# Order in which the layer-0 preparation blocks are issued, in a fused four-layer graph-network kernel

A Trainium2 kernel in Tile, reviewed for correctness before it was run.

## The reference

~~~python
import numpy as np
import jax
import jax.numpy as jnp
def _softmax(x, axis=-1):
    return jax.nn.softmax(x, axis=axis)
def _gelu(x):
    return jax.nn.gelu(x, approximate=True)
def _silu(x):
    return jax.nn.silu(x)
def _sigmoid(x):
    return jax.nn.sigmoid(x)
def _layernorm(x, axis=-1, eps=1e-5):
    m = jnp.mean(x, axis=axis, keepdims=True)
    v = jnp.var(x, axis=axis, keepdims=True)
    return (x - m) / jnp.sqrt(v + eps)
def _scatter_add(tgt, idx, src, axis=0):
    return tgt.at[idx].add(src)
def _segment_sum(src, seg, n):
    return jax.ops.segment_sum(src, seg, n)
kernel_name = 'mk_adj_preln_d4_adj_64_f27973'
def setup_inputs(seed: int = 0):
    np.random.seed(seed)
    _w = jnp.asarray
    def _rec_inputs():
        import jax
        import jax.numpy as jnp
        _gk = jax.random.key(seed)
        x = -0.000929 + 1 * jax.random.normal(jax.random.fold_in(_gk, 1), (4096, 64), jnp.float32)
        _a = jax.random.bernoulli(jax.random.fold_in(_gk, 2), 0.00195312, (4096, 4096))
        _a = jnp.logical_or(_a, jnp.swapaxes(_a, -1, -2))
        _a = jnp.logical_or(_a, jnp.eye(4096, dtype=bool))
        _af = _a.astype(jnp.float32)
        _af = _af * jax.random.uniform(jax.random.fold_in(_gk, 3), (4096, 4096), jnp.float32, 0.05, 1)
        adj = _af
        return x, adj
    x, adj = _rec_inputs()
    def _L0_gnn_setup():
        import jax, jax.numpy as jnp
        import numpy as np
        N = 16384
        IN_DIM = 64
        OUT_DIM = 64
        key = jax.random.key(seed)
        k1, k2, k3, k4 = jax.random.split(key, 4)
        x = jax.random.normal(k1, (N, IN_DIM), dtype=jnp.float32)
        adj = jax.random.uniform(k2, (N, N), dtype=jnp.float32)
        bound = 1.0 / np.sqrt(IN_DIM)
        W = jax.random.uniform(k3, (OUT_DIM, IN_DIM), dtype=jnp.float32, minval=-bound, maxval=bound)
        b = jax.random.uniform(k4, (OUT_DIM,), dtype=jnp.float32, minval=-bound, maxval=bound)
        return {'x': x, 'adj': adj, 'W': W, 'b': b}
    _L0_gnn_all = _L0_gnn_setup()
    _L0_gnn_in = {k: v for k, v in _L0_gnn_all.items() if k in ('W', 'b', )}
    del _L0_gnn_all
    def _L1_gnn_setup():
        import jax, jax.numpy as jnp
        import numpy as np
        import math
        N = 12288
        D = 64
        SCALE0 = math.log(10.0)
        def lorentz_linear(x, W, b, scale):
            h = x @ W.T + b
            time = jax.nn.sigmoid(h[:, :1]) * jnp.exp(scale) + 1.1
            xn = h[:, 1:]
            sq = jnp.clip(jnp.sum(xn * xn, axis=-1, keepdims=True), 1e-08, None)
            s = (time * time - 1.0) / sq
            return jnp.concatenate([time, xn * jnp.sqrt(s)], axis=-1)
        key = jax.random.key(seed)
        ks = jax.random.split(key, 8)
        stdv = 1.0 / math.sqrt(D)
        x = jax.random.normal(ks[0], (N, D), dtype=jnp.float32)
        adj = (jax.random.uniform(ks[1], (N, N)) < 0.002).astype(jnp.float32)
        W = jax.random.uniform(ks[2], (D, D), minval=-stdv, maxval=stdv, dtype=jnp.float32)
        Wq = jax.random.uniform(ks[3], (D, D), minval=-stdv, maxval=stdv, dtype=jnp.float32)
        Wk = jax.random.uniform(ks[4], (D, D), minval=-stdv, maxval=stdv, dtype=jnp.float32)
        z = jnp.zeros((D,), dtype=jnp.float32)
        sc = jnp.asarray(SCALE0, dtype=jnp.float32)
        return {'x': x, 'adj': adj, 'W': W, 'b': z, 'scale': sc, 'Wq': Wq, 'bq': z, 'scale_q': sc, 'Wk': Wk, 'bk': z, 'scale_k': sc, 'att_bias': jnp.asarray(20.0, dtype=jnp.float32), 'att_scale': jnp.asarray(math.sqrt(D), dtype=jnp.float32)}
    _L1_gnn_all = _L1_gnn_setup()
    _L1_gnn_in = {k: v for k, v in _L1_gnn_all.items() if k in ('W', 'b', 'scale', 'Wq', 'bq', 'scale_q', 'Wk', 'bk', 'scale_k', 'att_bias', 'att_scale', )}
    del _L1_gnn_all
    def _L2_gnn_setup():
        import jax, jax.numpy as jnp
        import numpy as np
        CURV = 1.0
        MIN_NORM = 1e-15
        TANH_CLIP = 1.0 - 1e-05
        def _mobius_add(x, y, c):
            x2 = jnp.sum(x * x, axis=-1, keepdims=True)
            y2 = jnp.sum(y * y, axis=-1, keepdims=True)
            xy = jnp.sum(x * y, axis=-1, keepdims=True)
            num = (1.0 + 2.0 * c * xy + c * y2) * x + (1.0 - c * x2) * y
            den = 1.0 + 2.0 * c * xy + c ** 2 * x2 * y2
            return num / jnp.maximum(den, MIN_NORM)
        def _logmap(x, y, c):
            sub = _mobius_add(-x, y, c)
            sub_norm = jnp.maximum(jnp.linalg.norm(sub, axis=-1, keepdims=True), MIN_NORM)
            x2 = jnp.sum(x * x, axis=-1, keepdims=True)
            lam_x = 2.0 / jnp.maximum(1.0 - c * x2, MIN_NORM)
            sqrt_c = jnp.sqrt(c)
            arg = jnp.clip(sqrt_c * sub_norm, 0.0, TANH_CLIP)
            return 2.0 / (sqrt_c * lam_x) * jnp.arctanh(arg) * sub / sub_norm
        def _expmap(x, v, c):
            v_norm = jnp.maximum(jnp.linalg.norm(v, axis=-1, keepdims=True), MIN_NORM)
            x2 = jnp.sum(x * x, axis=-1, keepdims=True)
            lam_x = 2.0 / jnp.maximum(1.0 - c * x2, MIN_NORM)
            sqrt_c = jnp.sqrt(c)
            second = jnp.tanh(sqrt_c * lam_x * v_norm / 2.0) * v / (sqrt_c * v_norm)
            return _mobius_add(x, second, c)
        key = jax.random.key(seed)
        k1, k2, k3 = jax.random.split(key, 3)
        N, C_IN, C_OUT = (1536, 64, 64)
        x = jax.random.normal(k1, (N, C_IN), dtype=jnp.float32) * 0.03
        adj = (jax.random.uniform(k2, (N, N)) < 0.02).astype(jnp.float32)
        bound = 1.0 / np.sqrt(C_IN)
        weight = jax.random.uniform(k3, (C_IN, C_OUT), dtype=jnp.float32, minval=-bound, maxval=bound)
        bias = jnp.zeros((C_OUT,), dtype=jnp.float32)
        return {'x': x, 'adj': adj, 'weight': weight, 'bias': bias}
    _L2_gnn_all = _L2_gnn_setup()
    _L2_gnn_in = {k: v for k, v in _L2_gnn_all.items() if k in ('weight', 'bias', )}
    del _L2_gnn_all
    def _L3_gnn_setup():
        import jax, jax.numpy as jnp
        import numpy as np
        N, D_IN, D_OUT = (8192, 64, 64)
        MAX_NEIGH = 100
        DECAY = 0.5
        key = jax.random.key(seed)
        k1, k2, k3, k4 = jax.random.split(key, 4)
        stdv = 1.0 / np.sqrt(D_OUT)
        inputs = {'input': jax.random.normal(k1, (N, D_IN), dtype=jnp.float32), 'adj': jax.random.randint(k2, (N, N), 0, 2).astype(jnp.float32), 'weight': jax.random.uniform(k3, (D_IN, D_OUT), minval=-stdv, maxval=stdv, dtype=jnp.float32), 'bias': jax.random.uniform(k4, (D_OUT,), minval=-stdv, maxval=stdv, dtype=jnp.float32)}
        return inputs
    _L3_gnn_all = _L3_gnn_setup()
    _L3_gnn_in = {k: v for k, v in _L3_gnn_all.items() if k in ('weight', 'bias', )}
    del _L3_gnn_all
    return {
        "x": x,
        "adj": adj,
        "L0_gnn_W": _L0_gnn_in["W"],
        "L0_gnn_b": _L0_gnn_in["b"],
        "L1_gnn_W": _L1_gnn_in["W"],
        "L1_gnn_b": _L1_gnn_in["b"],
        "L1_gnn_scale": _L1_gnn_in["scale"],
        "L1_gnn_Wq": _L1_gnn_in["Wq"],
        "L1_gnn_bq": _L1_gnn_in["bq"],
        "L1_gnn_scale_q": _L1_gnn_in["scale_q"],
        "L1_gnn_Wk": _L1_gnn_in["Wk"],
        "L1_gnn_bk": _L1_gnn_in["bk"],
        "L1_gnn_scale_k": _L1_gnn_in["scale_k"],
        "L1_gnn_att_bias": _L1_gnn_in["att_bias"],
        "L1_gnn_att_scale": _L1_gnn_in["att_scale"],
        "L2_gnn_weight": _L2_gnn_in["weight"],
        "L2_gnn_bias": _L2_gnn_in["bias"],
        "L3_gnn_weight": _L3_gnn_in["weight"],
        "L3_gnn_bias": _L3_gnn_in["bias"],
    }
def reference(x, adj, L0_gnn_W, L0_gnn_b, L1_gnn_W, L1_gnn_b, L1_gnn_scale, L1_gnn_Wq, L1_gnn_bq, L1_gnn_scale_q, L1_gnn_Wk, L1_gnn_bk, L1_gnn_scale_k, L1_gnn_att_bias, L1_gnn_att_scale, L2_gnn_weight, L2_gnn_bias, L3_gnn_weight, L3_gnn_bias):
    import jax
    import jax.numpy as jnp
    def _L0_gnn_ref(x, adj, W, b):
        import jax, jax.numpy as jnp
        import numpy as np
        N = 16384
        IN_DIM = 64
        OUT_DIM = 64
        h = adj @ x
        h = h @ W.T + b
        return jax.nn.relu(h)
    def _L1_gnn_ref(x, adj, W, b, scale, Wq, bq, scale_q, Wk, bk, scale_k, att_bias, att_scale):
        import jax, jax.numpy as jnp
        import numpy as np
        import math
        N = 12288
        D = 64
        SCALE0 = math.log(10.0)
        def lorentz_linear(x, W, b, scale):
            h = x @ W.T + b
            time = jax.nn.sigmoid(h[:, :1]) * jnp.exp(scale) + 1.1
            xn = h[:, 1:]
            sq = jnp.clip(jnp.sum(xn * xn, axis=-1, keepdims=True), 1e-08, None)
            s = (time * time - 1.0) / sq
            return jnp.concatenate([time, xn * jnp.sqrt(s)], axis=-1)
        h = lorentz_linear(x, W, b, scale)
        q = lorentz_linear(h, Wq, bq, scale_q)
        k = lorentz_linear(h, Wk, bk, scale_k)
        qm = jnp.concatenate([-q[:, :1], q[:, 1:]], axis=-1)
        att = 2.0 + 2.0 * (qm @ k.T)
        att = jax.nn.sigmoid(att / att_scale + att_bias)
        att = adj * att
        support = att @ h
        inner = -support[:, :1] ** 2 + jnp.sum(support[:, 1:] ** 2, axis=-1, keepdims=True)
        denorm = jnp.sqrt(jnp.clip(jnp.abs(-inner), 1e-08, None))
        return support / denorm
    def _L2_gnn_ref(x, adj, weight, bias):
        import jax, jax.numpy as jnp
        import numpy as np
        CURV = 1.0
        MIN_NORM = 1e-15
        TANH_CLIP = 1.0 - 1e-05
        def _mobius_add(x, y, c):
            x2 = jnp.sum(x * x, axis=-1, keepdims=True)
            y2 = jnp.sum(y * y, axis=-1, keepdims=True)
            xy = jnp.sum(x * y, axis=-1, keepdims=True)
            num = (1.0 + 2.0 * c * xy + c * y2) * x + (1.0 - c * x2) * y
            den = 1.0 + 2.0 * c * xy + c ** 2 * x2 * y2
            return num / jnp.maximum(den, MIN_NORM)
        def _logmap(x, y, c):
            sub = _mobius_add(-x, y, c)
            sub_norm = jnp.maximum(jnp.linalg.norm(sub, axis=-1, keepdims=True), MIN_NORM)
            x2 = jnp.sum(x * x, axis=-1, keepdims=True)
            lam_x = 2.0 / jnp.maximum(1.0 - c * x2, MIN_NORM)
            sqrt_c = jnp.sqrt(c)
            arg = jnp.clip(sqrt_c * sub_norm, 0.0, TANH_CLIP)
            return 2.0 / (sqrt_c * lam_x) * jnp.arctanh(arg) * sub / sub_norm
        def _expmap(x, v, c):
            v_norm = jnp.maximum(jnp.linalg.norm(v, axis=-1, keepdims=True), MIN_NORM)
            x2 = jnp.sum(x * x, axis=-1, keepdims=True)
            lam_x = 2.0 / jnp.maximum(1.0 - c * x2, MIN_NORM)
            sqrt_c = jnp.sqrt(c)
            second = jnp.tanh(sqrt_c * lam_x * v_norm / 2.0) * v / (sqrt_c * v_norm)
            return _mobius_add(x, second, c)
        c = CURV
        deg = jnp.maximum(adj.sum(axis=1, keepdims=True), 1e-08)
        w = adj / deg
        log_ij = _logmap(x[:, None, :], x[None, :, :], c)
        agg = jnp.einsum('ij,ijc->ic', w, log_ij)
        transformed = agg @ weight + bias
        origin = jnp.zeros_like(transformed)
        return _expmap(origin, transformed, c)
    def _L3_gnn_ref(input, adj, weight, bias):
        import jax, jax.numpy as jnp
        import numpy as np
        N, D_IN, D_OUT = (8192, 64, 64)
        MAX_NEIGH = 100
        DECAY = 0.5
        support = input @ weight
        mask = (adj != 0).astype(support.dtype)
        rank = jnp.cumsum(mask, axis=1)
        deg = rank[:, -1:]
        k = jnp.minimum(deg, float(MAX_NEIGH))
        pos = rank - (deg - k)
        w = mask * jnp.where(pos > 0, DECAY ** (k - pos), 0.0)
        out = w @ support + bias
        return out
    h = jnp.maximum(_layernorm(x, axis=-1), 0.0)
    x = x + _L0_gnn_ref(h, adj, L0_gnn_W, L0_gnn_b)
    h = jnp.maximum(_layernorm(x, axis=-1), 0.0)
    x = x + _L1_gnn_ref(h, adj, L1_gnn_W, L1_gnn_b, L1_gnn_scale, L1_gnn_Wq, L1_gnn_bq, L1_gnn_scale_q, L1_gnn_Wk, L1_gnn_bk, L1_gnn_scale_k, L1_gnn_att_bias, L1_gnn_att_scale)
    h = jnp.maximum(_layernorm(x, axis=-1), 0.0)
    x = x + _L2_gnn_ref(h, adj, L2_gnn_weight, L2_gnn_bias)
    h = jnp.maximum(_layernorm(x, axis=-1), 0.0)
    x = x + _L3_gnn_ref(h, adj, L3_gnn_weight, L3_gnn_bias)
    return x
~~~

## The kernel before

This version deadlocked:

~~~text
DeadlockException: Deadlock detected!
Tile r2_2398 (needed by I-2399, InstMemset from kernel.py::201) is waiting for a slot of tag 'r2' (without tag= or offset=, a tile's tag is its name) of pool 'rows' (bufs=2); all of that tag's slots are held by r2_1958, r2_2178.
Tile l2_2405 (needed by I-2406, InstMemset from kernel.py::209) is waiting for a slot of tag 'l2' (without tag= or offset=, a tile's tag is its name) of pool 'rows' (bufs=2); all of that tag's slots are held by l2_1965, l2_2185.
Tile adj_405 (needed by I-406, InstDMACopy from kernel.py::304) is waiting for a slot of tag 'adj' (without tag= or offset=, a tile's tag is its name) of pool 'adjp' (bufs=6); all of that tag's slots are held by adj_382, adj_384, adj_389, adj_393, adj_397, adj_401.
Tile hT_292 (needed by I-298, InstTensorCopy from kernel.py::128) is waiting for a slot of tag 'hT' (without tag= or offset=, a tile's tag is its name) of pool 'rows' (bufs=2); all of that tag's slots are held by hT_278, hT_285.
Tile tr_307 (needed by I-308, InstMatmult from kernel.py::127) is waiting for a slot of tag 'tr' (without tag= or offset=, a tile's tag is its name) of pool 'ps_tr' (bufs=2); all of that tag's slots are held by tr_293, tr_300.
Tile h_218 (needed by I-272, InstTensorScalarPtr from kernel.py::122) is waiting for a slot of tag 'h' (without tag= or offset=, a tile's tag is its name) of pool 'rows' (bufs=2); all of that tag's slots are held by h_198, h_208.
[cut]
~~~

~~~python
import math
from contextlib import ExitStack
import concourse.bass as bass
import concourse.tile as tile
from concourse import mybir
from concourse.masks import make_identity, make_lower_triangular
from concourse._compat import with_exitstack
F32 = mybir.dt.float32
BF16 = mybir.dt.bfloat16
U8 = mybir.dt.uint8
AF = mybir.ActivationFunctionType
ALU = mybir.AluOpType
AX = mybir.AxisListType
PSUM = bass.MemoryType.PSUM
P = 128
D = 64
N = 4096
NC = N // P
W = 512
NB = N // W
CB = W // P
G = 2
NG = NC // G
LN_EPS = 1e-5
MIN_NORM = 1e-15
TANH_CLIP = 1.0 - 1e-05
MAX_NEIGH = 100
D2_MIN = 1e-18
S_SMALL = 0.02
@with_exitstack
def kernel_body(ctx: ExitStack, tc: tile.TileContext, a: dict, out: bass.AP):
    nc = tc.nc
    adjT = a["adjT"]
    const = ctx.enter_context(tc.tile_pool(name="const", bufs=1))
    keep = ctx.enter_context(tc.tile_pool(name="keep", bufs=1))
    adjp = ctx.enter_context(tc.tile_pool(name="adjp", bufs=6))
    rows = ctx.enter_context(tc.tile_pool(name="rows", bufs=2))
    ps_mm = ctx.enter_context(tc.tile_pool(name="ps_mm", bufs=2, space=PSUM))
    ps_acc = ctx.enter_context(tc.tile_pool(name="ps_acc", bufs=2, space=PSUM))
    ps_tr = ctx.enter_context(tc.tile_pool(name="ps_tr", bufs=2, space=PSUM))
    x = keep.tile([P, NC, D], F32, name="x")
    for q in range(4):
        s = slice(q * NC // 4, (q + 1) * NC // 4)
        nc.sync.dma_start(out=x[:, s, :], in_=a["x"][:, s, :])
    ident = const.tile([P, P], F32, name="ident")
    make_identity(nc, ident)
    def param(name, shape, src):
        t = const.tile(shape, F32, name=name)
        nc.scalar.dma_start(out=t, in_=src)
        return t
    W0T = param("W0T", [D, D], a["W0T"])
    b0 = param("b0", [D, 1], a["b0"])
    W1T = param("W1T", [D, D], a["W1T"])
    b1 = param("b1", [P, 1, D], a["b1"].to_broadcast([P, 1, D]))
    WqkT = const.tile([D, 2 * D], F32, name="WqkT")
    nc.scalar.dma_start(out=WqkT[:, 0:D], in_=a["WqT"])
    nc.scalar.dma_start(out=WqkT[:, D : 2 * D], in_=a["WkT"])
    bqk = const.tile([P, 2, D], F32, name="bqk")
    nc.scalar.dma_start(out=bqk[:, 0:1, :], in_=a["bq"].to_broadcast([P, 1, D]))
    nc.scalar.dma_start(out=bqk[:, 1:2, :], in_=a["bk"].to_broadcast([P, 1, D]))
    scal = const.tile([P, 5], F32, name="scal")
    for n, name in enumerate(("scale", "scale_q", "scale_k", "att_bias", "att_scale")):
        nc.scalar.dma_start(out=scal[:, n : n + 1], in_=a[name].to_broadcast([P, 1]))
    W2 = param("W2", [D, D], a["W2"])
    b2 = param("b2", [P, 1, D], a["b2"].to_broadcast([P, 1, D]))
    W3 = param("W3", [D, D], a["W3"])
    b3 = param("b3", [D, 1], a["b3"])
    eps = const.tile([P, 1], F32, name="eps")
    nc.vector.memset(eps, LN_EPS)
    one = const.tile([P, 1], F32, name="one")
    nc.vector.memset(one, 1.0)
    es = const.tile([P, 3], F32, name="es")
    nc.scalar.activation(es, scal[:, 0:3], AF.Exp)
    att_a = const.tile([P, 1], F32, name="att_a")
    nc.vector.reciprocal(att_a, scal[:, 4:5])
    nc.vector.tensor_scalar(att_a, att_a, 2.0, None, ALU.mult)
    att_b = const.tile([P, 1], F32, name="att_b")
    nc.vector.tensor_add(att_b, att_a, scal[:, 3:4])
    sel = const.tile([D + 2, P], F32, name="sel")
    nc.vector.memset(sel, 0.0)
    nc.vector.memset(sel[D : D + 2, :], 1.0)
    nc.vector.memset(sel[D : D + 1, :], -1.0)
    rowD = const.tile([P, D + 2], F32, name="rowD")
    nc.vector.memset(rowD, 0.0)
    nc.vector.memset(rowD[:, D : D + 1], 1.0)
    after_f = const.tile([P, P], F32, name="after_f")
    make_lower_triangular(nc, after_f, val=1.0, diag=False)
    after = const.tile([P, P], BF16, name="after")
    nc.vector.tensor_copy(after, after_f)
    ones_bf = const.tile([P, P], BF16, name="ones_bf")
    nc.vector.memset(ones_bf, 1.0)
    deg = keep.tile([P, NC, 1], F32, name="deg")
    HA = keep.tile([P, NC, D + 2], F32, name="HA")
    RT = keep.tile([D + 2, N], F32, name="RT")
    LT = keep.tile([D + 2, N], F32, name="LT")
    Bc = keep.tile([P, NC, 1], F32, name="Bc")
    SUP = keep.tile([P, NC, D], F32, name="SUP")
    nc.gpsimd.memset(HA[:, :, D : D + 1], 0.0)
    nc.gpsimd.memset(HA[:, :, D + 1 : D + 2], 1.0)
    def cs(ib):
        return slice(ib * CB, (ib + 1) * CB)
    def ws(ib):
        return slice(ib * W, (ib + 1) * W)
    def rt(name, shape, **kw):
        return rows.tile(shape, F32, tag=name, name=name, **kw)
    def layernorm_relu(ib, h):
        xs = x[:, cs(ib), :]
        m = rt("ln_m", [P, CB, 1])
        nc.vector.tensor_reduce(m, xs, AX.X, ALU.add)
        nc.vector.tensor_scalar(m, m, 1.0 / D, None, ALU.mult)
        xc = rt("ln_xc", [P, CB, D])
        nc.vector.tensor_sub(xc, xs, m.to_broadcast([P, CB, D]))
        sq = rt("r_sq", [P, CB, D])
        nc.vector.tensor_mul(sq, xc, xc)
        v = rt("ln_v", [P, CB, 1])
        nc.vector.tensor_reduce(v, sq, AX.X, ALU.add)
        yield
        r = rt("ln_r", [P, CB, 1])
        nc.scalar.activation(r, v, AF.Sqrt, scale=1.0 / D, bias=eps)
        nc.vector.reciprocal(r, r)
        nc.vector.tensor_mul(xc, xc, r.to_broadcast([P, CB, D]))
        nc.vector.tensor_scalar(h, xc, 0.0, None, ALU.max)
        yield
    def transposed(src, k, to):
        ps = ps_tr.tile([P, W], F32, tag="tr", name="tr")
        for c in range(CB):
            nc.tensor.transpose(ps[:k, c * P : (c + 1) * P], src[:, c, :], ident)
        nc.scalar.copy(to, ps[:k, :])
    def by_row(src, k):
        ps = ps_tr.tile([P, W], F32, tag="tr", name="tr")
        v = ps[:, : CB * k].rearrange("p (c k) -> p c k", k=k)
        for c in range(CB):
            nc.tensor.transpose(v[:, c, :], src[:, c * P : (c + 1) * P], ident[:k, :k])
        return v
    def times(hT, w, n):
        ps = ps_tr.tile([P, W], F32, tag="tr", name="tr")
        v = ps[:, : CB * n].rearrange("p (c n) -> p c n", n=n)
        for c in range(CB):
            nc.tensor.matmul(v[:, c, :], hT[:, c * P : (c + 1) * P], w, start=True, stop=True)
        return v
    def lorentz(hb, g, e, to):
        tm = rt("lo_t", [P, 2 * CB, 1])[:, :g]
        nc.scalar.activation(tm, hb[:, :, 0:1], AF.Sigmoid)
        sq = rt("lo_sq", [P, 2 * CB, D])[:, :g]
        nc.vector.tensor_mul(sq, hb, hb)
        n = rt("lo_n", [P, 2 * CB, 1])[:, :g]
        nc.vector.tensor_reduce(n, sq[:, :, 1:D], AX.X, ALU.add)
        nc.vector.tensor_scalar(n, n, 1e-08, None, ALU.max)
        nc.vector.reciprocal(n, n)
        yield
        for i, ei in enumerate(e):
            part = tm.rearrange("p (c i) o -> p c i o", i=len(e))[:, :, i, :]
            nc.vector.tensor_scalar(part, part, ei, 1.1, ALU.mult, ALU.add)
        s = rt("lo_s", [P, 2 * CB, 1])[:, :g]
        nc.vector.tensor_mul(s, tm, tm)
        nc.vector.tensor_scalar(s, s, -1.0, None, ALU.add)
        nc.vector.tensor_mul(s, s, n)
        nc.scalar.activation(s, s, AF.Sqrt)
        yield
        nc.vector.tensor_mul(to, hb, s.to_broadcast([P, g, D]))
        nc.vector.tensor_copy(to[:, :, 0:1], tm)
        yield
    def before0(ib, st):
        h = rt("h", [P, CB, D])
        yield from layernorm_relu(ib, h)
        hT = rt("hT", [D, W])
        transposed(h, D, hT)
        yield
        nc.vector.tensor_copy(st["G"][:, cs(ib), 0:D], times(hT, W0T, D))
    def before1(ib, st):
        h = rt("h", [P, CB, D])
        yield from layernorm_relu(ib, h)
        hT = rt("hT", [D, W])
        transposed(h, D, hT)
        yield
        hb = rt("hb", [P, CB, D])
        nc.vector.tensor_add(hb, times(hT, W1T, D), b1.to_broadcast([P, CB, D]))
        hl = st["HL"][:, cs(ib), :]
        yield from lorentz(hb, CB, [es[:, 0:1]], hl)
        hlT = rt("hT", [D, W])
        transposed(hl, D, hlT)
        yield
        qk = times(hlT, WqkT, 2 * D)
        qkb = rt("qkb", [P, CB, 2 * D])
        bflat = bqk.rearrange("p i d -> p (i d)").unsqueeze(1)
        nc.vector.tensor_add(qkb, qk, bflat.to_broadcast([P, CB, 2 * D]))
        yield
        qkl = rt("qkl", [P, CB, 2, D])
        yield from lorentz(
            qkb.rearrange("p c (i d) -> p (c i) d", d=D), 2 * CB, [es[:, 1:2], es[:, 2:3]],
            qkl.rearrange("p c i d -> p (c i) d"),
        )
        nc.vector.tensor_scalar(qkl[:, :, 0, 0:1], qkl[:, :, 0, 0:1], -1.0, None, ALU.mult)
        transposed(qkl[:, :, 0, :], D, st["qT"][:, ws(ib)])
        yield
        transposed(qkl[:, :, 1, :], D, st["kT"][:, ws(ib)])
    def before2(ib, st):
        h = HA[:, cs(ib), 0:D]
        yield from layernorm_relu(ib, h)
        r = rt("r2", [P, CB, D + 2])
        nc.gpsimd.memset(r[:, :, D + 1 : D + 2], 1.0)
        sq = rt("r_sq", [P, CB, D])
        nc.vector.tensor_mul(sq, h, h)
        nc.vector.tensor_reduce(r[:, :, D : D + 1], sq, AX.X, ALU.add)
        nc.vector.tensor_copy(r[:, :, 0:D], h)
        bc = Bc[:, cs(ib), :]
        nc.vector.tensor_scalar(bc, r[:, :, D : D + 1], -1.0, 1.0, ALU.mult, ALU.add)
        l = rt("l2", [P, CB, D + 2])
        nc.gpsimd.memset(l[:, :, D : D + 1], 1.0)
        nc.vector.tensor_copy(l[:, :, D + 1 : D + 2], r[:, :, D : D + 1])
        nc.vector.tensor_scalar(l[:, :, 0:D], h, -2.0, None, ALU.mult)
        yield
        transposed(r, D + 2, RT[:, ws(ib)])
        yield
        transposed(l, D + 2, LT[:, ws(ib)])
    def before3(ib, st):
        h = rt("h", [P, CB, D])
        yield from layernorm_relu(ib, h)
        hT = rt("hT", [D, W])
        transposed(h, D, hT)
        yield
        nc.vector.tensor_copy(SUP[:, cs(ib), :], times(hT, W3, D))
    def after0(ib, acc, st):
        e = rt("e", [D + 2, W])
        nc.vector.tensor_scalar(e[0:D, :], acc[0:D, :], b0, 0.0, ALU.add, ALU.max)
        nc.vector.tensor_copy(e[D : D + 1, :], acc[D : D + 1, :])
        yield
        v = by_row(e[0 : D + 1, :], D + 1)
        nc.vector.tensor_add(x[:, cs(ib), :], x[:, cs(ib), :], v[:, :, 0:D])
        nc.vector.tensor_copy(deg[:, cs(ib), :], v[:, :, D : D + 1])
        yield
    def after1(ib, acc, st):
        e = rt("e", [D + 2, W])
        nc.vector.tensor_copy(e[0:D, :], acc[0:D, :])
        yield
        s = rt("sup", [P, CB, D])
        nc.vector.tensor_copy(s, by_row(e[0:D, :], D))
        sq = rt("r_sq", [P, CB, D])
        nc.vector.tensor_mul(sq, s, s)
        n = rt("r_n", [P, CB, 1])
        nc.vector.tensor_reduce(n, sq[:, :, 1:D], AX.X, ALU.add)
        nc.vector.tensor_sub(n, n, sq[:, :, 0:1])
        m = rt("r_m", [P, CB, 1])
        nc.vector.tensor_scalar(m, n, -1.0, None, ALU.mult)
        nc.vector.tensor_max(n, n, m)
        nc.vector.tensor_scalar(n, n, 1e-08, None, ALU.max)
        yield
        nc.scalar.activation(n, n, AF.Sqrt)
        nc.vector.reciprocal(n, n)
        nc.vector.tensor_mul(s, s, n.to_broadcast([P, CB, D]))
        nc.vector.tensor_add(x[:, cs(ib), :], x[:, cs(ib), :], s)
        yield
    def after2(ib, acc, st):
        e = rt("e", [D + 2, W])
        nc.scalar.copy(e, acc[0 : D + 2, :])
        yield
        t = rt("t2", [P, CB, D + 2])
        nc.vector.tensor_copy(t, by_row(e, D + 2))
        h, bc = HA[:, cs(ib), 0:D], Bc[:, cs(ib), :]
        z = rt("r_n", [P, CB, 1])
        nc.vector.tensor_mul(z, bc, t[:, :, D + 1 : D + 2])
        nc.vector.tensor_add(z, z, t[:, :, D : D + 1])
        v = rt("sup", [P, CB, D])
        nc.vector.tensor_mul(v, t[:, :, 0:D], bc.to_broadcast([P, CB, D]))
        hz = rt("r_sq", [P, CB, D])
        nc.vector.tensor_mul(hz, h, z.to_broadcast([P, CB, D]))
        nc.vector.tensor_sub(v, v, hz)
        yield
        f = rt("r_m", [P, CB, 1])
        nc.vector.tensor_scalar(f, deg[:, cs(ib), :], 1e-08, None, ALU.max)
        nc.vector.reciprocal(f, f)
        c = rt("r_c", [P, CB, 1])
        nc.vector.tensor_scalar(c, bc, MIN_NORM, 0.5, ALU.max, ALU.mult)
        nc.vector.tensor_mul(f, f, c)
        nc.vector.tensor_mul(v, v, f.to_broadcast([P, CB, D]))
        vT = rt("hT", [D, W])
        transposed(v, D, vT)
        yield
        tr = rt("hb", [P, CB, D])
        nc.vector.tensor_add(tr, times(vT, W2, D), b2.to_broadcast([P, CB, D]))
        nc.vector.tensor_mul(hz, tr, tr)
        n = rt("r_n", [P, CB, 1])
        nc.vector.tensor_reduce(n, hz, AX.X, ALU.add)
        nc.vector.tensor_scalar(n, n, MIN_NORM * MIN_NORM, None, ALU.max)
        yield
        nc.scalar.activation(n, n, AF.Sqrt)
        th = rt("r_c", [P, CB, 1])
        nc.scalar.activation(th, n, AF.Tanh)
        nc.vector.reciprocal(n, n)
        nc.vector.tensor_mul(th, th, n)
        yield
        nc.vector.tensor_mul(tr, tr, th.to_broadcast([P, CB, D]))
        nc.vector.tensor_add(x[:, cs(ib), :], x[:, cs(ib), :], tr)
        yield
    def after3(ib, acc, st):
        e = rt("e", [D + 2, W])
        nc.vector.tensor_scalar(e[0:D, :], acc[0:D, :], b3, None, ALU.add)
        yield
        o = rt("sup", [P, CB, D])
        nc.vector.tensor_add(o, x[:, cs(ib), :], by_row(e[0:D, :], D))
        nc.sync.dma_start(out=out[:, cs(ib), :], in_=o)
    def load(ib, g):
        t = adjp.tile([P, G, W], F32, tag="adj", name="adj")
        nc.sync.dma_start(out=t, in_=adjT[ib, g])
        return t
    def run(stages, groups, done, st):
        work = [(ib, n) for ib in range(NB) for n in range(NG)]
        tail, state = [], {}
        depth = len(stages)
        for step in range(len(work) + depth - 1):
            for k in range(depth):
                at = step - k
                if 0 <= at < len(work):
                    ib, n = work[at]
                    d = state.setdefault(at, {"ib": ib, "n": n, "g": groups[n]})
                    stages[k](d)
                    if k == depth - 1:
                        if n == NG - 1:
                            tail.append(done(ib, d["acc"]))
                        del state[at]
            if tail and next(tail[0], StopIteration) is StopIteration:
                tail.pop(0)
        for gen in tail:
            for _ in gen:
                pass
    accs = {}
    def acc_of(d):
        if d["n"] == 0:
            accs["now"] = ps_acc.tile([D + 2, W], F32, tag="acc", name="acc")
        d["acc"] = accs["now"]
        return d["acc"]
    up, down = list(range(NG)), list(range(NG - 1, -1, -1))
    with tc.tile_pool(name="p01", bufs=1) as p01, tc.tile_pool(name="w01", bufs=3) as w01:
        st = {
            "G": p01.tile([P, NC, D + 1], F32, name="G"),
            "HL": p01.tile([P, NC, D], F32, name="HL"),
            "qT": p01.tile([D, N], F32, name="qT"),
            "kT": p01.tile([D, N], F32, name="kT"),
        }
        nc.gpsimd.memset(st["G"][:, :, D : D + 1], 1.0)
        first = [before0(ib, st) for ib in range(NB)]
        while first:
            first = [g for g in first if next(g, StopIteration) is not StopIteration]
        def l0_load(d):
            d["adj"] = load(d["ib"], d["g"])
        def l0_sum(d):
            acc = acc_of(d)
            for c in range(G):
                nc.tensor.matmul(
                    acc[: D + 1, :], st["G"][:, d["g"] * G + c, :], d["adj"][:, c, :],
                    start=(d["n"] == 0 and c == 0), stop=(d["n"] == NG - 1 and c == G - 1),
                )
        def l0_done(ib, acc):
            yield from after0(ib, acc, st)
            yield from before1(ib, st)
        run([l0_load, l0_sum], up, l0_done, st)
        def l1_att(d):
            d["adj"] = load(d["ib"], d["g"])
            ps = ps_mm.tile([P, G, W], F32, tag="mm", name="mm")
            for c in range(G):
                j = d["g"] * G + c
                nc.tensor.matmul(
                    ps[:, c, :], st["kT"][:, j * P : (j + 1) * P], st["qT"][:, ws(d["ib"])],
                    start=True, stop=True,
                )
            s = w01.tile([P, G, W], F32, tag="sig", name="sig")
            nc.scalar.activation(s, ps, AF.Sigmoid, scale=att_a, bias=att_b)
            nc.vector.tensor_mul(s, s, d["adj"])
            d["att"] = s
        def l1_sum(d):
            acc = acc_of(d)
            for c in range(G):
                nc.tensor.matmul(
                    acc[:D, :], st["HL"][:, d["g"] * G + c, :], d["att"][:, c, :],
                    start=(d["n"] == 0 and c == 0), stop=(d["n"] == NG - 1 and c == G - 1),
                )
        def l1_done(ib, acc):
            yield from after1(ib, acc, st)
            yield from before2(ib, st)
        run([l1_att, l1_sum], up, l1_done, st)
    with tc.tile_pool(name="w2", bufs=2) as w2:
        brow = {}
        def wt(name, **kw):
            return w2.tile([P, G, W], F32, tag=name, name=name, **kw)
        def l2_dist(d):
            ib = d["ib"]
            d["adj"] = load(ib, d["g"])
            if d["n"] == 0:
                ps = ps_tr.tile([P, W], F32, tag="tr", name="tr")
                nc.tensor.matmul(ps, sel, RT[:, ws(ib)], start=True, stop=True)
                brow[ib] = w2.tile([P, W], F32, tag="brow", name="brow")
                nc.scalar.copy(brow[ib], ps)
            ps = ps_mm.tile([P, G, W], F32, tag="mm", name="mm")
            d2, den, lg = wt("d2", bufs=3), wt("den", bufs=3), wt("lg", bufs=3)
            for c in range(G):
                j = d["g"] * G + c
                nc.tensor.matmul(
                    ps[:, c, :], LT[:, j * P : (j + 1) * P], RT[:, ws(ib)], start=True, stop=True
                )
            nc.vector.tensor_scalar(d2, ps, D2_MIN, None, ALU.max)
            for c in range(G):
                nc.vector.scalar_tensor_tensor(
                    den[:, c, :], brow[ib], Bc[:, d["g"] * G + c, :], d2[:, c, :],
                    ALU.mult, ALU.add,
                )
            nc.vector.tensor_scalar(den, den, MIN_NORM, None, ALU.max)
            nc.scalar.activation(lg, d2, AF.Ln)
            nc.scalar.activation(den, den, AF.Ln)
            s = wt("s")
            nc.gpsimd.tensor_sub(s, lg, den)
            nc.gpsimd.tensor_add(den, lg, den)
            d.update(d2=d2, q=den, lg=lg, s=s)
        def l2_tanh(d):
            s, l1, q = d["s"], d["lg"], d["q"]
            nc.scalar.activation(s, s, AF.Exp, scale=0.5)
            nc.scalar.activation(q, q, AF.Exp, scale=-0.5)
            nc.vector.tensor_scalar(s, s, TANH_CLIP, None, ALU.min)
            l2, t = wt("l2"), wt("t")
            nc.scalar.activation(t, s, AF.Square, scale=math.sqrt(2.0 / 3.0))
            nc.scalar.activation(l1, s, AF.Ln, scale=1.0, bias=one)
            nc.scalar.activation(l2, s, AF.Ln, scale=-1.0, bias=one)
            m = w2.tile([P, G, W], U8, tag="m", name="m")
            nc.vector.tensor_scalar(m, s, S_SMALL, None, ALU.is_lt)
            for c in range(G):
                nc.vector.scalar_tensor_tensor(
                    t[:, c, :], t[:, c, :], 2.0, s[:, c, :], ALU.add, ALU.mult
                )
            nc.vector.tensor_sub(l1, l1, l2)
            nc.vector.copy_predicated(l1, m, t)
            w = wt("w")
            nc.gpsimd.tensor_mul(w, l1, q)
            nc.gpsimd.tensor_mul(w, w, d["adj"])
            wd = wt("wd")
            nc.gpsimd.tensor_mul(wd, w, d["d2"])
            d.update(w=w, wd=wd)
        def l2_sum(d):
            acc = acc_of(d)
            for c in range(G):
                nc.tensor.matmul(
                    acc, HA[:, d["g"] * G + c, :], d["w"][:, c, :],
                    start=(d["n"] == 0 and c == 0), stop=False,
                )
                nc.tensor.matmul(
                    acc, rowD, d["wd"][:, c, :],
                    start=False, stop=(d["n"] == NG - 1 and c == G - 1),
                )
        def l2_done(ib, acc):
            yield from after2(ib, acc, None)
            yield from before3(ib, None)
        run([l2_dist, l2_tanh, l2_sum], up, l2_done, None)
    with tc.tile_pool(name="w3", bufs=3) as w3:
        seen = {}
        def l3_rank(d):
            d["adj"] = load(d["ib"], d["g"])
            m = w3.tile([P, G, W], BF16, tag="mask", name="mask")
            nc.vector.tensor_scalar(m, d["adj"], 0.0, None, ALU.not_equal)
            ps = ps_mm.tile([P, G, W], F32, tag="mm", name="mm")
            for c in range(G - 1, -1, -1):
                last = d["n"] == 0 and c == G - 1
                nc.tensor.matmul(ps[:, c, :], after, m[:, c, :], start=True, stop=last)
                if not last:
                    nc.tensor.matmul(ps[:, c, :], ones_bf, seen["s"], start=False, stop=True)
                s = w3.tile([P, W], BF16, tag="seen", name="seen", bufs=4)
                if last:
                    nc.gpsimd.tensor_copy(s, m[:, c, :])
                else:
                    nc.gpsimd.tensor_add(s, seen["s"], m[:, c, :])
                seen["s"] = s
            e = w3.tile([P, G, W], F32, tag="pow", name="pow")
            nc.scalar.activation(e, ps, AF.Exp, scale=-math.log(2.0))
            w = w3.tile([P, G, W], F32, tag="wt", name="wt")
            for c in range(G):
                nc.vector.scalar_tensor_tensor(
                    w[:, c, :], ps[:, c, :], float(MAX_NEIGH), m[:, c, :], ALU.is_lt, ALU.mult
                )
            nc.vector.tensor_mul(w, w, e)
            d["w"] = w
        def l3_sum(d):
            acc = acc_of(d)
            for c in range(G - 1, -1, -1):
                nc.tensor.matmul(
                    acc[:D, :], SUP[:, d["g"] * G + c, :], d["w"][:, c, :],
                    start=(d["n"] == 0 and c == G - 1), stop=(d["n"] == NG - 1 and c == 0),
                )
        run([l3_rank, l3_sum], down, lambda ib, acc: after3(ib, acc, None), None)
def kernel(**inputs):
    import numpy as _np
    import concourse.bacc as _bacc
    import concourse.tile as _tile
    from concourse import mybir as _mybir
    from concourse.bass_utils import run_bass_kernel_spmd as _run
    v = {k: _np.asarray(a) for k, a in inputs.items()}
    adjT = v["adj"].T.reshape(NG, G, P, NB, W).transpose(3, 0, 2, 1, 4)
    laid = {
        "x": v["x"].reshape(NC, P, D).transpose(1, 0, 2),
        "adjT": adjT,
        "W0T": v["L0_gnn_W"].T,
        "b0": v["L0_gnn_b"].reshape(D, 1),
        "W1T": v["L1_gnn_W"].T,
        "b1": v["L1_gnn_b"].reshape(1, 1, D),
        "WqT": v["L1_gnn_Wq"].T,
        "bq": v["L1_gnn_bq"].reshape(1, 1, D),
        "WkT": v["L1_gnn_Wk"].T,
        "bk": v["L1_gnn_bk"].reshape(1, 1, D),
        "scale": v["L1_gnn_scale"].reshape(1, 1),
        "scale_q": v["L1_gnn_scale_q"].reshape(1, 1),
        "scale_k": v["L1_gnn_scale_k"].reshape(1, 1),
        "att_bias": v["L1_gnn_att_bias"].reshape(1, 1),
        "att_scale": v["L1_gnn_att_scale"].reshape(1, 1),
        "W2": v["L2_gnn_weight"],
        "b2": v["L2_gnn_bias"].reshape(1, 1, D),
        "W3": v["L3_gnn_weight"],
        "b3": v["L3_gnn_bias"].reshape(D, 1),
    }
    nc = _bacc.Bacc("TRN2", target_bir_lowering=False, num_devices=1)
    arrays, args = {}, {}
    for name, a in laid.items():
        a = _np.ascontiguousarray(a)
        arrays[f"in_{name}_dram"] = a
        args[name] = nc.dram_tensor(f"in_{name}_dram", a.shape, _mybir.dt.from_np(a.dtype), kind="ExternalInput").ap()
    out = nc.dram_tensor("out_0_dram", (P, NC, D), F32, kind="ExternalOutput").ap()
    with _tile.TileContext(nc) as tc:
        kernel_body(tc, args, out)
    r = _run(nc, [arrays], core_ids=[0])
    got = r.results[0]["out_0_dram"]
    return _np.ascontiguousarray(_np.asarray(got).transpose(1, 0, 2).reshape(N, D))
~~~

## The change

The kernel runs four pre-norm adjacency layers over 4096 nodes, streaming the transposed adjacency in 512-column blocks. Node features and the small per-node tables stay resident in SBUF. The change issues the eight layer-0 preparation blocks one after another instead of interleaving them step by step. Each block's layernorm, transpose and projection then come in code order before the next block's, using the two-slot `rows` and `ps_tr` pools.

~~~diff
--- before.py
+++ after.py
@@ -337,11 +337,11 @@
             "qT": p01.tile([D, N], F32, name="qT"),
             "kT": p01.tile([D, N], F32, name="kT"),
         }
         nc.gpsimd.memset(st["G"][:, :, D : D + 1], 1.0)
-        first = [before0(ib, st) for ib in range(NB)]
-        while first:
-            first = [g for g in first if next(g, StopIteration) is not StopIteration]
+        for ib in range(NB):
+            for _ in before0(ib, st):
+                pass
         def l0_load(d):
             d["adj"] = load(d["ib"], d["g"])
         def l0_sum(d):
             acc = acc_of(d)
~~~

## The check

The check is the build for the chip, then a run in the instruction-level simulator with its race detector on. The run must end, and the outputs must be finite and agree with the reference within bounds. The ways it can end:

A. it passes
B. a data race: two accesses to the same memory (SBUF, PSUM or DRAM) that nothing orders, a PSUM bank conflict among them
C. a semaphore race: a wait that different increments can meet, or an increment or clear that is not ordered with a wait and can change what the wait sees
D. deadlock or hang: instructions wait on each other for ever, whether the build finds the cycle, the simulator stops, or the run times out
E. NaN or inf turns up in an output or on the way
F. wrong values: finite, but they differ from the reference by more than the check allows
G. a read of memory that was never written or still holds another tile's data, or an access out of bounds
H. the build refuses the kernel: no space, an operand or instruction that the hardware rules do not allow, or a check of the builder such as low-precision accumulation
I. the chip stops the program with an error

## The review, before the run

**Slots (highest risk).** The old round-robin wrote `tr` tiles in the order T0..T7 (transposes), then M0..M7 (products). With two `hT` slots, `hT` 2 waits for M0, M0 comes after T7 in tag order, and T7 cannot start until T2 is copied into `hT` 2. That is a cycle. With `for _ in before0(ib, st): pass` the order is T0, M0, T1, M1, so every wait points back to earlier code.

A slot deadlock now needs some tile k whose first write precedes, in code order, the last access to tile k-bufs. Tag by tag:
- `tr` (2): `transposed`, `by_row` and `times` results are always consumed before the next yield. The `brow` product is copied at once.
- `rows` tags (2): only `tail[0]` advances, so two tails never interleave. The layer-0 tail needs 15 `next` calls and a new tail arrives every 16 steps. In `after2`, `hz` lives across yields, but no other `r_sq` tile is written meanwhile.
- `r2` and `l2` in `rows`: the GpSimd memsets can take slots early, still in code order, and they block nothing earlier.
- `adj` (6): last read at most one step after its load.
- `acc` (2): read at the first `next` of its tail, in the step that closes the block.
- `sig` (3): written at step k, read at k+1.
- `d2`, `den`, `lg` (3) and `s` (2): dead after step k+1. `w` and `wd` (2) are written at k+1 and read at k+2.
- `seen` (4): each tile is needed only by the next chunk.

**Space.** PSUM is `mm` 2×2 banks, `acc` 2 and `tr` 2, exactly 8. SBUF per partition is about 5152 (`const`) + 57856 (`keep`) + 24576 (`adjp`) + 37632 (`rows`) = 125216 bytes. `w2` adds 83968, giving 209184. The Trainium skill's page "SBUF — State Buffer" puts the usable size near 208 KiB, or 212992, leaving about 3.8 KB. The `p01` phase needs 186784. This margin deserves the least trust.

**PSUM groups.** Each `acc` has one `start`, at n==0 on the first c. The `rowD` product continues with `start=False`. In `l3_rank` each c slice of `ps` is its own bank, so its `start` clears nothing else. Products packed into one `tr` bank use disjoint columns and never accumulate. No VectorE instruction has two PSUM inputs, and GpSimd touches none. In layer 3, ScalarE's `Exp` and VectorE's `is_lt` both read `ps`; the scheduler serializes same-bank access.

**Uninitialised reads.** `G` column D, both extra `HA` columns, and all 66 columns of `r` and `l` are written. `after0` writes rows 0..64 of `e` and reads those. `after1` and `after3` use 0..63, and `after2` fills 66. Partition starts are 0 or 64.

**Ordering of shared state.** `x[:, cs(ib), :]` is updated by its own block's tail and then read by the next preparation. `run` drains its tails before the next layer needs `HL`, `kT`, `HA` or `SUP` for all nodes. Operand tracking covers each of these.

**Layout and mathematics.** `adjT[ib, g]` holds adj[i, j] with j on partitions. `LT`/`RT` give |hi-hj|², and `den` = (1-|hi|²)(1-|hj|²)+d2 matches the Möbius denominator. The regrouping with `z` in `after2` is correct. In layer 3, `after` counts strictly later rows in a chunk and `ones_bf` adds later chunks. `seen` never exceeds 32, which is exact in bf16.

**Numerics.** `Ln` inputs are at least 1e-18 and 1e-15, 1-s is at least about 1e-5, and `deg` is at least 0.05 through the diagonal. Squared norms after layernorm and relu are around 32, so `bc` is clamped to 1e-15 and layer 2 adds about 1e-15. Its cancellation near i=j is harmless provided it stays finite, and it does. Layer 1's Lorentz sum is timelike, so its root is well conditioned above the shared 1e-8 clip.

**Remaining doubt.** The tight `w2` space, the orientation produced by `make_lower_triangular`, and the uint8 mask in `copy_predicated` are not fully settled by the visible code.

A 0.79, B 0.03, C 0.01, D 0.05, E 0.02, F 0.04, G 0.02, H 0.03, I 0.01
Forecast: A

## The result

The version passed the check.

## Why

**The earlier try shows what the change removes.** In the old round-robin, each block's transpose product (T) is written in the third round and its projection product (M) in the fourth. Both use tag `tr`, so the tag order is T0..T7, M0..M7.

The printed numbers can be counted, each tile or instruction taking one. A block takes 10 in round one, 5 in round two and 7 in round three. `h_218` is written by I-272, a gap of 54, and the gap for block b is 84-5b, so it is block 6 and block 0's `h` is 158. Round three then starts at 278. `hT_278` and `hT_285` are blocks 0 and 1, `hT_292` is block 2, `tr_293` and `tr_300` are T2 and T3, and `tr_307` is T4.

In code order the copy into `hT_292` comes before M0, the read that would free `hT_278`. `tr_307` comes after T2 and T3 and also before M0. So `hT_292` waits for M0, M0 waits behind T4 in tag `tr`, and T4 waits for T2 to be copied into `hT_292`. The `h` wait follows from this, because blocks 4 and 5 still hold both slots. So does the `adj` wait, because the six loaded tiles (chunks 0 to 11) need `G` from M0, M1 and M2.

**After the change** the order is T0, M0, T1, M1:

~~~python
for _ in before0(ib, st):
    pass
~~~

T1 needs a slot that only earlier code holds, and the slot for `hT` 2 needs only M0, which is already behind it. The same holds for `h` and `ln_xc`.

**Interleaving that remains.** `run` advances only `tail[0]`, so two blocks' `rows` tiles never alternate. The longest tail, `after0` plus `before1`, takes 15 `next` calls against `NG` = 16 steps.

**Pipeline slots.** In layer 2, `w` and `wd` are written in `l2_tanh` and read one step later in `l2_sum`. The next pair is written just before that read, so the two default slots are exactly used. `d2`, `den` and `lg` have three and die one step after they are written.

**PSUM.** `mm` takes 4 banks, `acc` 2 and `tr` 2, which is all 8. Each `acc` group has one `start`, and the `rowD` product uses `start=False`. A second `start` on `rowD` would have dropped part of the sum.

**Small slip.** Restoring a round-robin over groups of four blocks would bring the cycle back. T2 and T3 would hold both `tr` slots while waiting for `hT`, and M0 could get none. Groups of three close no such cycle by this count. Neither was run.

**Not settled by the pass.**
- After layernorm and relu, squared norms are near 32, so `nc.vector.tensor_scalar(c, bc, MIN_NORM, 0.5, ALU.max, ALU.mult)` gives about 5e-16. Layer 2 then adds something of the order of 1e-15 or less to `x`, so an error in layer 2 that keeps this factor and stays finite would hardly show.
- Mean degree is about 17, so the limit of `MAX_NEIGH` in layer 3 is probably never reached.
- The build accepted the space, but no tool printed how much is left.

## On a chip

The Trainium skill's page "ScalarE: Activation LUTs" says that exp and sqrt are table fits and not exact in fp32. Nothing shown says how closely the simulator follows the tables for `Ln`, `Exp`, `Sqrt`, `Sigmoid` and `Tanh`, so the size of the error on a chip is open, and no chip run is shown.

## The review in hindsight

The forecast was right. The deciding step was writing both issue orders out for tag `tr`: "the order T0..T7 (transposes), then M0..M7 (products)" against "T0, M0, T1, M1". It then went through many of the other tags (not `mm`, `brow`, `mask`, `pow` or `wt`, nor `l2`, `t` and `m` of `w2`) with one test, whether a tile's first write precedes the last access to the tile `bufs` places earlier. The count of 15 `next` calls against 16 steps showed that each tail ends before the next arrives, so each `acc` is read in the step that closes its block; that tails do not interleave already follows from advancing only `tail[0]`.

The cycle was described through T7. The deadlock report allows it to be placed more tightly: T2 and T3 hold the slots and T4 is the first `tr` waiter.

One wording is loose. "`bc` is clamped to 1e-15" is true only of the scratch tile `c`; `bc` itself stays near -31 and feeds `z`, `v` and `den` unclamped. The conclusion that layer 2 adds next to nothing, of the order of 1e-15 or less, still stands. The review did not add that this leaves layer 2's algebra almost untested by the comparison.

The `w2` space, named as deserving the least trust, was accepted by the build.

## What to carry to other kernels

When work items are issued step by step in turn, write out the first-write order of every shared tag over all items, and check that no item's later tile queues behind another item's earlier tile that waits on it. Two tags with few slots can close a cycle together although each looks sufficient alone. Finishing one item in code order before starting the next made these slot waits point at earlier code here; tiles within one item, and tiles kept across items, still need the same check. When a comparison passes, also work out how much each stage adds to the output, since a stage that adds 1e-15 is barely checked.
